# # Batch-sized input and output transfers, with parts of the setup and per-head instruction order rearranged on three engines

A Trainium2 kernel in raw Bass, reviewed for correctness before it was run.

## The reference

~~~python
import numpy as np
import jax
import jax.numpy as jnp
def _softmax(x, axis=-1):
    return jax.nn.softmax(x, axis=axis)
def _gelu(x):
    return jax.nn.gelu(x, approximate=True)
def _silu(x):
    return jax.nn.silu(x)
def _sigmoid(x):
    return jax.nn.sigmoid(x)
def _layernorm(x, axis=-1, eps=1e-05):
    m = jnp.mean(x, axis=axis, keepdims=True)
    v = jnp.var(x, axis=axis, keepdims=True)
    return (x - m) / jnp.sqrt(v + eps)
def _scatter_add(tgt, idx, src, axis=0):
    return tgt.at[idx].add(src)
def _segment_sum(src, seg, n):
    return jax.ops.segment_sum(src, seg, n)
kernel_name = 'mk_prb_d1_jaxref_r8_7717f1'
def setup_inputs(seed: int=0):
    np.random.seed(seed)
    _w = jnp.asarray
    def _L0_attn_setup():
        import jax, jax.numpy as jnp
        import numpy as np
        EPS_NORM = 1e-05
        EPS_L2 = 1e-06
        CHUNK = 128
        def _short_conv(x, w):
            K = w.shape[1]
            T = x.shape[1]
            xp = jnp.pad(x, ((0, 0), (K - 1, 0), (0, 0)))
            y = sum((xp[:, i:i + T, :] * w[:, i] for i in range(K)))
            return jax.nn.silu(y)
        def _l2norm(x):
            return x * jax.lax.rsqrt(jnp.sum(x * x, axis=-1, keepdims=True) + EPS_L2)
        def _kda_scan(q, k, v, gk, beta):
            B, T, H, Dk = q.shape
            Dv = v.shape[-1]
            NC = T // CHUNK
            def c4(x):
                return jnp.transpose(x.reshape(B, NC, CHUNK, H, x.shape[-1]), (1, 2, 0, 3, 4))
            qc, kc, vc, gc = (c4(q), c4(k), c4(v), c4(gk))
            bc = jnp.transpose(beta.reshape(B, NC, CHUNK, H), (1, 2, 0, 3))
            def step(S, inp):
                q_t, k_t, v_t, g_t, b_t = inp
                S = S * jnp.exp(g_t)[..., None]
                err = v_t - jnp.einsum('bhk,bhkv->bhv', k_t, S)
                S = S + b_t[..., None, None] * (k_t[..., None] * err[..., None, :])
                o_t = jnp.einsum('bhk,bhkv->bhv', q_t, S)
                return (S, o_t)
            @jax.checkpoint
            def chunk_fn(S, xs):
                return jax.lax.scan(step, S, xs)
            S0 = jnp.zeros((B, H, Dk, Dv), q.dtype)
            _, o = jax.lax.scan(chunk_fn, S0, (qc, kc, vc, gc, bc))
            return jnp.transpose(o.reshape(T, B, H, Dv), (1, 0, 2, 3))
        def _forward(hidden_states, q_w, k_w, v_w, q_conv_w, k_conv_w, v_conv_w, f_w1, f_w2, b_w, A_log, dt_bias, g_w1, g_w2, g_b2, o_norm_w, o_w):
            B, T, D = hidden_states.shape
            H = A_log.shape[0]
            Dv = o_norm_w.shape[0]
            Dk = q_w.shape[1] // H
            q = _short_conv(hidden_states @ q_w, q_conv_w).reshape(B, T, H, Dk)
            k = _short_conv(hidden_states @ k_w, k_conv_w).reshape(B, T, H, Dk)
            v = _short_conv(hidden_states @ v_w, v_conv_w).reshape(B, T, H, Dv)
            g = (hidden_states @ f_w1 @ f_w2).reshape(B, T, H, Dk)
            gk = -jnp.exp(A_log)[:, None] * jax.nn.softplus(g + dt_bias.reshape(H, Dk))
            beta = jax.nn.sigmoid(hidden_states @ b_w)
            q = _l2norm(q) * Dk ** (-0.5)
            k = _l2norm(k)
            o = _kda_scan(q, k, v, gk, beta)
            gate = (hidden_states @ g_w1 @ g_w2 + g_b2).reshape(B, T, H, Dv)
            o = o * jax.lax.rsqrt(jnp.mean(o * o, axis=-1, keepdims=True) + EPS_NORM) * o_norm_w
            o = o * jax.nn.sigmoid(gate)
            return o.reshape(B, T, H * Dv) @ o_w
        key = jax.random.key(seed)
        B, T, D = (2, 512, 256)
        H, Dk, Dv = (16, 128, 128)
        KD, VD = (H * Dk, H * Dv)
        Kc = 4
        ks = jax.random.split(key, 16)
        s = 0.02
        n = lambda kk, sh: jax.random.normal(kk, sh, jnp.float32) * s
        return dict(hidden_states=jax.random.normal(ks[0], (B, T, D), jnp.float32), q_w=n(ks[1], (D, KD)), k_w=n(ks[2], (D, KD)), v_w=n(ks[3], (D, VD)), q_conv_w=n(ks[4], (KD, Kc)), k_conv_w=n(ks[5], (KD, Kc)), v_conv_w=n(ks[6], (VD, Kc)), f_w1=n(ks[7], (D, Dv)), f_w2=n(ks[8], (Dv, KD)), b_w=n(ks[9], (D, H)), A_log=jnp.log(jax.random.uniform(ks[10], (H,), jnp.float32, 1.0, 16.0)), dt_bias=jnp.zeros((KD,), jnp.float32), g_w1=n(ks[11], (D, Dv)), g_w2=n(ks[12], (Dv, VD)), g_b2=jnp.zeros((VD,), jnp.float32), o_norm_w=jnp.ones((Dv,), jnp.float32), o_w=n(ks[13], (VD, D)))
    _L0_attn_in = _L0_attn_setup()
    def _L0_ffn_setup():
        import jax, jax.numpy as jnp
        import numpy as np
        HIDDEN = 256
        INTER = 1024
        SCALE = 64.0
        def fwht(x):
            orig_shape = x.shape
            n = orig_shape[-1]
            x = x.reshape(-1, n)
            h = 1
            while h < n:
                x = x.reshape(-1, n // (2 * h), 2, h)
                a, b = (x[:, :, 0, :], x[:, :, 1, :])
                x = jnp.stack([a + b, a - b], axis=2).reshape(-1, n)
                h *= 2
            return (x / jnp.sqrt(jnp.asarray(n, x.dtype))).reshape(orig_shape)
        key = jax.random.key(seed)
        ks = jax.random.split(key, 8)
        inp = jax.random.normal(ks[0], (4, 256, HIDDEN), dtype=jnp.float32)
        SU_ug = jnp.where(jax.random.bernoulli(ks[1], 0.5, (HIDDEN,)), 1.0, -1.0).astype(jnp.float32)
        SU_dp = jnp.where(jax.random.bernoulli(ks[2], 0.5, (INTER,)), 1.0, -1.0).astype(jnp.float32)
        Wscale_ug = jax.random.uniform(ks[3], (2 * INTER,), jnp.float32, 0.5, 1.5)
        Wscale_dp = jax.random.uniform(ks[4], (HIDDEN,), jnp.float32, 0.5, 1.5)
        W_up = jax.random.normal(ks[5], (INTER, HIDDEN), dtype=jnp.float32) * 0.02
        W_gate = jax.random.normal(ks[6], (INTER, HIDDEN), dtype=jnp.float32) * 0.02
        W_down = jax.random.normal(ks[7], (HIDDEN, INTER), dtype=jnp.float32) * 0.02
        return {'input': inp, 'SU_ug': SU_ug, 'SU_dp': SU_dp, 'Wscale_ug': Wscale_ug, 'Wscale_dp': Wscale_dp, 'W_up': W_up, 'W_gate': W_gate, 'W_down': W_down}
    _L0_ffn_in = _L0_ffn_setup()
    _d = {'L0_attn_hidden_states': _L0_attn_in['hidden_states'], 'L0_attn_q_w': _L0_attn_in['q_w'], 'L0_attn_k_w': _L0_attn_in['k_w'], 'L0_attn_v_w': _L0_attn_in['v_w'], 'L0_attn_q_conv_w': _L0_attn_in['q_conv_w'], 'L0_attn_k_conv_w': _L0_attn_in['k_conv_w'], 'L0_attn_v_conv_w': _L0_attn_in['v_conv_w'], 'L0_attn_f_w1': _L0_attn_in['f_w1'], 'L0_attn_f_w2': _L0_attn_in['f_w2'], 'L0_attn_b_w': _L0_attn_in['b_w'], 'L0_attn_A_log': _L0_attn_in['A_log'], 'L0_attn_dt_bias': _L0_attn_in['dt_bias'], 'L0_attn_g_w1': _L0_attn_in['g_w1'], 'L0_attn_g_w2': _L0_attn_in['g_w2'], 'L0_attn_g_b2': _L0_attn_in['g_b2'], 'L0_attn_o_norm_w': _L0_attn_in['o_norm_w'], 'L0_attn_o_w': _L0_attn_in['o_w'], 'L0_ffn_SU_ug': _L0_ffn_in['SU_ug'], 'L0_ffn_SU_dp': _L0_ffn_in['SU_dp'], 'L0_ffn_Wscale_ug': _L0_ffn_in['Wscale_ug'], 'L0_ffn_Wscale_dp': _L0_ffn_in['Wscale_dp'], 'L0_ffn_W_up': _L0_ffn_in['W_up'], 'L0_ffn_W_gate': _L0_ffn_in['W_gate'], 'L0_ffn_W_down': _L0_ffn_in['W_down']}
    _x0 = _d['L0_attn_hidden_states']
    _d['L0_attn_hidden_states'] = jax.random.normal(jax.random.fold_in(jax.random.key(seed), 1), (2, 512, 256), dtype=_x0.dtype)
    del _x0
    return _d
def reference(L0_attn_hidden_states, L0_attn_q_w, L0_attn_k_w, L0_attn_v_w, L0_attn_q_conv_w, L0_attn_k_conv_w, L0_attn_v_conv_w, L0_attn_f_w1, L0_attn_f_w2, L0_attn_b_w, L0_attn_A_log, L0_attn_dt_bias, L0_attn_g_w1, L0_attn_g_w2, L0_attn_g_b2, L0_attn_o_norm_w, L0_attn_o_w, L0_ffn_SU_ug, L0_ffn_SU_dp, L0_ffn_Wscale_ug, L0_ffn_Wscale_dp, L0_ffn_W_up, L0_ffn_W_gate, L0_ffn_W_down):
    def _L0_attn_ref(hidden_states, q_w, k_w, v_w, q_conv_w, k_conv_w, v_conv_w, f_w1, f_w2, b_w, A_log, dt_bias, g_w1, g_w2, g_b2, o_norm_w, o_w):
        import jax, jax.numpy as jnp
        import numpy as np
        EPS_NORM = 1e-05
        EPS_L2 = 1e-06
        CHUNK = 128
        def _short_conv(x, w):
            K = w.shape[1]
            T = x.shape[1]
            xp = jnp.pad(x, ((0, 0), (K - 1, 0), (0, 0)))
            y = sum((xp[:, i:i + T, :] * w[:, i] for i in range(K)))
            return jax.nn.silu(y)
        def _l2norm(x):
            return x * jax.lax.rsqrt(jnp.sum(x * x, axis=-1, keepdims=True) + EPS_L2)
        def _kda_scan(q, k, v, gk, beta):
            B, T, H, Dk = q.shape
            Dv = v.shape[-1]
            NC = T // CHUNK
            def c4(x):
                return jnp.transpose(x.reshape(B, NC, CHUNK, H, x.shape[-1]), (1, 2, 0, 3, 4))
            qc, kc, vc, gc = (c4(q), c4(k), c4(v), c4(gk))
            bc = jnp.transpose(beta.reshape(B, NC, CHUNK, H), (1, 2, 0, 3))
            def step(S, inp):
                q_t, k_t, v_t, g_t, b_t = inp
                S = S * jnp.exp(g_t)[..., None]
                err = v_t - jnp.einsum('bhk,bhkv->bhv', k_t, S)
                S = S + b_t[..., None, None] * (k_t[..., None] * err[..., None, :])
                o_t = jnp.einsum('bhk,bhkv->bhv', q_t, S)
                return (S, o_t)
            @jax.checkpoint
            def chunk_fn(S, xs):
                return jax.lax.scan(step, S, xs)
            S0 = jnp.zeros((B, H, Dk, Dv), q.dtype)
            _, o = jax.lax.scan(chunk_fn, S0, (qc, kc, vc, gc, bc))
            return jnp.transpose(o.reshape(T, B, H, Dv), (1, 0, 2, 3))
        def _forward(hidden_states, q_w, k_w, v_w, q_conv_w, k_conv_w, v_conv_w, f_w1, f_w2, b_w, A_log, dt_bias, g_w1, g_w2, g_b2, o_norm_w, o_w):
            B, T, D = hidden_states.shape
            H = A_log.shape[0]
            Dv = o_norm_w.shape[0]
            Dk = q_w.shape[1] // H
            q = _short_conv(hidden_states @ q_w, q_conv_w).reshape(B, T, H, Dk)
            k = _short_conv(hidden_states @ k_w, k_conv_w).reshape(B, T, H, Dk)
            v = _short_conv(hidden_states @ v_w, v_conv_w).reshape(B, T, H, Dv)
            g = (hidden_states @ f_w1 @ f_w2).reshape(B, T, H, Dk)
            gk = -jnp.exp(A_log)[:, None] * jax.nn.softplus(g + dt_bias.reshape(H, Dk))
            beta = jax.nn.sigmoid(hidden_states @ b_w)
            q = _l2norm(q) * Dk ** (-0.5)
            k = _l2norm(k)
            o = _kda_scan(q, k, v, gk, beta)
            gate = (hidden_states @ g_w1 @ g_w2 + g_b2).reshape(B, T, H, Dv)
            o = o * jax.lax.rsqrt(jnp.mean(o * o, axis=-1, keepdims=True) + EPS_NORM) * o_norm_w
            o = o * jax.nn.sigmoid(gate)
            return o.reshape(B, T, H * Dv) @ o_w
        return _forward(hidden_states, q_w, k_w, v_w, q_conv_w, k_conv_w, v_conv_w, f_w1, f_w2, b_w, A_log, dt_bias, g_w1, g_w2, g_b2, o_norm_w, o_w)
    def _L0_ffn_ref(input, SU_ug, SU_dp, Wscale_ug, Wscale_dp, W_up, W_gate, W_down):
        import jax, jax.numpy as jnp
        import numpy as np
        HIDDEN = 256
        INTER = 1024
        SCALE = 64.0
        def fwht(x):
            orig_shape = x.shape
            n = orig_shape[-1]
            x = x.reshape(-1, n)
            h = 1
            while h < n:
                x = x.reshape(-1, n // (2 * h), 2, h)
                a, b = (x[:, :, 0, :], x[:, :, 1, :])
                x = jnp.stack([a + b, a - b], axis=2).reshape(-1, n)
                h *= 2
            return (x / jnp.sqrt(jnp.asarray(n, x.dtype))).reshape(orig_shape)
        n = SU_ug.shape[0]
        x = input.reshape(-1, n)
        x = fwht(x * SU_ug) / SCALE
        x_up = x @ W_up.T * (Wscale_ug[:INTER] * SCALE)
        x_gate = x @ W_gate.T * (Wscale_ug[INTER:] * SCALE)
        x = jax.nn.silu(x_gate) * x_up
        x = fwht(x * SU_dp) / SCALE
        x = x @ W_down.T * (Wscale_dp * SCALE)
        return x.reshape(input.shape)
    x = L0_attn_hidden_states
    xn = _layernorm(x, axis=-1)
    x = x + _L0_attn_ref(xn, L0_attn_q_w, L0_attn_k_w, L0_attn_v_w, L0_attn_q_conv_w, L0_attn_k_conv_w, L0_attn_v_conv_w, L0_attn_f_w1, L0_attn_f_w2, L0_attn_b_w, L0_attn_A_log, L0_attn_dt_bias, L0_attn_g_w1, L0_attn_g_w2, L0_attn_g_b2, L0_attn_o_norm_w, L0_attn_o_w) + _L0_ffn_ref(xn, L0_ffn_SU_ug, L0_ffn_SU_dp, L0_ffn_Wscale_ug, L0_ffn_Wscale_dp, L0_ffn_W_up, L0_ffn_W_gate, L0_ffn_W_down)
    return x
_drawn_inputs = setup_inputs
def setup_inputs(seed=0):
    import zlib
    import numpy as np
    out = dict(_drawn_inputs(seed))
    spreads = {'L0_attn_dt_bias': (0.0, 2.0), 'L0_attn_g_b2': (0.0, 0.8), 'L0_attn_o_norm_w': (1.0, 0.6)}
    factors = {'L0_attn_q_w': 8.0,
     'L0_attn_k_w': 8.0,
     'L0_attn_v_w': 8.0,
     'L0_attn_q_conv_w': 8.0,
     'L0_attn_k_conv_w': 8.0,
     'L0_attn_v_conv_w': 8.0,
     'L0_attn_f_w1': 8.0,
     'L0_attn_f_w2': 8.0,
     'L0_attn_b_w': 8.0,
     'L0_attn_A_log': 8.0,
     'L0_attn_g_w1': 8.0,
     'L0_attn_g_w2': 8.0,
     'L0_attn_o_w': 8.0,
     'L0_ffn_Wscale_ug': 3.96,
     'L0_ffn_Wscale_dp': 5.509}
    for name, (base, spread) in spreads.items():
        noise = np.random.default_rng([zlib.crc32(name.encode()), seed]).standard_normal(out[name].shape)
        drawn = base * np.exp(spread * noise) if base else spread * noise
        out[name] = jnp.asarray(drawn.astype(out[name].dtype))
    for name, factor in factors.items():
        out[name] = (out[name] * factor).astype(out[name].dtype)
    return out
~~~

## The kernel before

This version passed the check below.

Parts that the change does not touch are left out, as marked.

~~~python
from contextlib import ExitStack
import numpy as np
import concourse.bass as bass
from concourse import mybir
F32 = mybir.dt.float32
U32 = mybir.dt.uint32
ALU = mybir.AluOpType
ACT = mybir.ActivationFunctionType
AX_X = mybir.AxisListType.X
P = 128
BATCH, SEQ, D = 2, 512, 256
HEADS = 16
TOK = BATCH * SEQ
NCH = TOK // P
CPB = SEQ // P
KT = D // P
INTER = 1024
FT = INTER // P
TAPS = 4
LEVELS = 7
LOW = 3
SUB = 1 << LOW
HIGH = LEVELS - LOW
C_MASK = 2 * P
C_SPREAD = C_MASK + 64 * LEVELS
C_BLOCK = C_SPREAD + SUB * P
C_STEP = C_BLOCK + P // SUB
CST_COLS = C_STEP + SUB
EPS_LN, EPS_L2, EPS_NORM = 1e-5, 1e-6, 1e-5
A_Q, A_K, A_F2, A_C = 0, KT * P, 2 * KT * P, 2 * KT * P + P
A_COLS = A_C + 16
B_V, B_G2, B_C = 0, KT * P, KT * P + P
B_COLS = B_C + 16
SUB_STEPS = 4 + 2 * (SUB - 1)
SC_PER_HEAD = LEVELS + 2
PJ_PREP, PJ_LEVEL, PJ_SCAN = 5, 3, 3
# ... lines 37 to 42 left out
def setup_block(nc, io, sb, ps, names):
    sem = {n: names.enter_context(nc.semaphore("setup_" + n)) for n in (
        "x_loaded", "const_loaded", "ffn_const_loaded", "small_w_loaded", "up_loaded", "gate_loaded", "down_loaded",
        "stats", "moments", "var", "rstd", "xn", "xn_T", "xn_T_copied", "signed_x", "x_mixed", "x_had", "x_had_copied",
        "w_scaled", "shared", "shared_copied", "beta_exp", "beta_step", "w_mixed", "w_had", "w_down_ready", "wdp_scaled",
        "gate_up", "silu", "y_ready", "down", "acc_ready", "hw_ready")}
    acc, xnT, lv, kq = sb["acc"], sb["xnT"], sb["lv"], sb["kq"]
    cst, ffc, small = sb["cst"], sb["oT"], sb["o_raw"]
    hadamard, ident = cst[:, 0:P], cst[:, P:2 * P]
# ... lines 52 to 58 left out
    wd = [kq[0], kq[1]]
    silu_t = [sb["q"], sb["a"]]
    su_ug, su_dp, wsc, wdp = ffc[:, 0:2], ffc[:, 2:10], ffc[:, 10:26], ffc[:, 32:288]
    wsc16, wdp32 = ffc[:, 288:304], ffc[:, 304:560]
    f_w1 = small[:, 0:256].rearrange("p (k n) -> p k n", k=KT)
    g_w1 = small[:, 256:512].rearrange("p (k n) -> p k n", k=KT)
    b_w = small[:, 512:544].rearrange("p (k n) -> p k n", k=KT)
    beta_tmp = small[:, 544:672]
    beta_tmp2 = small[:, 672:800]
    stats = [sb["v"][:, 16 * c:16 * c + 6] for c in range(NCH)]
    moments = [sb["v"][:, 128 + 4 * c:128 + 4 * c + 2] for c in range(NCH)]
    var_eps, rstd_all = sb["v"][:, 192:192 + NCH], sb["v"][:, 208:208 + NCH]
    rstd = [rstd_all[:, c:c + 1] for c in range(NCH)]
    def xn_tile(c):
        return xn[c // 4][:, (c % 4) * D:(c % 4 + 1) * D]
    with nc.Block() as block:
        @block.sync
        def _(sp):
            for c in range(NCH):
                sp.dma_start(acc[:, c, :], io["x"][c * P:(c + 1) * P, :]).then_inc(sem["x_loaded"], 16)
            sp.dma_start(cst[:, :], io["consts"]).then_inc(sem["const_loaded"], 16)
            sp.dma_start(sb["hw"][:, :], io["o_norm_w"]).then_inc(sem["const_loaded"], 16)
            sp.dma_start(small[:, 0:544], io["small_w"]).then_inc(sem["small_w_loaded"], 16)
            sp.dma_start(w_gate, io["w_gate"]).then_inc(sem["gate_loaded"], 16)
            sp.dma_start(w_up, io["w_up"]).then_inc(sem["up_loaded"], 16)
        @block.gpsimd
        def _(pool):
            pool.wait_ge(sem["var"], NCH)
            pool.tensor_tensor(rstd_all, var_eps, sb["powers"][:, 0:NCH], ALU.pow).then_inc(sem["rstd"], 1)
        @block.scalar
        def _(act):
            act.dma_start(ffc[:, 0:288], io["ffn_consts"]).then_inc(sem["ffn_const_loaded"], 16)
            act.dma_start(wd[0][:, :], io["w_down"]).then_inc(sem["down_loaded"], 16)
            for c in range(NCH):
                act.wait_ge(sem["xn_T"], c + 1)
                act.activation(xnT[:, :, c * P:(c + 1) * P],
                               ps[:, 512 * c:512 * c + 2 * P].rearrange("p (k t) -> p k t", k=KT),
                               ACT.Copy).then_inc(sem["xn_T_copied"], 1)
            for n, dst in enumerate((sb["f1T"], sb["g1T"])):
                act.wait_ge(sem["shared"], n + 1)
                act.activation(dst[:, :], ps[:, 1024 * n:1024 * n + 1024], ACT.Copy).then_inc(sem["shared_copied"], 1)
            act.wait_ge(sem["shared"], 3)
            act.activation(beta_tmp, ps[:, 2048:2176], ACT.Exp, scale=-1.0).then_inc(sem["beta_exp"], 1)
            for k in range(KT):
                act.wait_ge(sem["x_had"], k + 1)
                act.activation(x_had[:, k, :], ps[:, 1024 * k:1024 * (k + 1)], ACT.Copy).then_inc(sem["x_had_copied"], 1)
            act.wait_ge(sem["w_scaled"], 1)
            for f in range(FT):
                act.wait_ge(sem["gate_up"], f + 1)
                if f >= 2:
                    act.wait_ge(sem["y_ready"], f - 1)
                act.activation(silu_t[f % 2][:, :], ps[:, 2048 * (f % 2):2048 * (f % 2) + 1024], ACT.Silu,
                               scale=wsc16[:, FT + f:FT + f + 1]).then_inc(sem["silu"], 1)
        @block.vector
        def _(dve):
            for c in range(NCH):
                dve.wait_ge(sem["x_loaded"], 16 * NCH)
                dve.bn_stats(stats[c], acc[:, c, :]).then_inc(sem["stats"], 1)
            for c in range(NCH):
                dve.wait_ge(sem["stats"], c + 1)
                dve.bn_aggr(moments[c], stats[c]).then_inc(sem["moments"], 1)
            for c in range(NCH):
                dve.wait_ge(sem["moments"], c + 1)
                dve.tensor_scalar(var_eps[:, c:c + 1], moments[c][:, 1:2], EPS_LN, None, ALU.add)\
                   .then_inc(sem["var"], 1)
            for c in range(NCH):
                dve.wait_ge(sem["rstd"], 1)
                dve.tensor_scalar(xn_tile(c), acc[:, c, :], moments[c][:, 0:1], rstd[c], ALU.subtract,
                                  ALU.mult).then_inc(sem["xn"], 1)
            dve.wait_ge(sem["ffn_const_loaded"], 16)
            dve.tensor_scalar(wsc16, wsc, float(D) ** -0.5, None, ALU.mult).then_inc(sem["w_scaled"], 1)
            dve.tensor_scalar(wdp32, wdp, float(INTER) ** -0.5, None, ALU.mult).then_inc(sem["wdp_scaled"], 1)
            dve.wait_ge(sem["const_loaded"], 32)
            dve.tensor_scalar(sb["hw"][:, :], sb["hw"][:, :], 0.5, None, ALU.mult).then_inc(sem["hw_ready"], 1)
            dve.wait_ge(sem["xn_T_copied"], NCH)
            for k in range(KT):
                dve.tensor_scalar(signed[k][:, :], xnT[:, k, :], su_ug[:, k:k + 1], None, ALU.mult)\
                   .then_inc(sem["signed_x"], 1)
            dve.wait_ge(sem["signed_x"], 2)
            for k, op in enumerate((ALU.add, ALU.subtract)):
                dve.tensor_tensor(mixed[k][:, :], signed[0][:, :], signed[1][:, :], op).then_inc(sem["x_mixed"], 1)
            dve.wait_ge(sem["beta_exp"], 1)
            dve.tensor_scalar(beta_tmp2, beta_tmp, 1.0, None, ALU.add).then_inc(sem["beta_step"], 1)
            dve.wait_ge(sem["beta_step"], 1)
            dve.reciprocal(beta_tmp, beta_tmp2).then_inc(sem["beta_step"], 1)
            dve.wait_ge(sem["beta_step"], 2)
            dve.tensor_copy(sb["beta"][:, :].rearrange("p (h c) -> p h c", c=NCH),
                            beta_tmp.rearrange("p (c h) -> p h c", h=HEADS)).then_inc(sem["beta_step"], 1)
            dve.wait_ge(sem["down_loaded"], 16)
            for n in range(3):
                s = 256 << n
                a = wd[n % 2][:, :].rearrange("p (n two s) -> p n two s", two=2, s=s)
                b = wd[(n + 1) % 2][:, :].rearrange("p (n two s) -> p n two s", two=2, s=s)
                wait(dve, sem["w_mixed"], 2 * n)
                for half, op in enumerate((ALU.add, ALU.subtract)):
                    dve.tensor_tensor(b[:, :, half, :], a[:, :, 0, :], a[:, :, 1, :], op).then_inc(sem["w_mixed"], 1)
            dve.wait_ge(sem["w_had"], 1)
            dve.wait_ge(sem["wdp_scaled"], 1)
            for f in range(FT):
                dve.scalar_tensor_tensor(wd[0][:, D * f:D * f + D], ps[:, 2048 + D * f:2048 + D * f + D],
                                         su_dp[:, f:f + 1], wdp32, ALU.mult, ALU.mult).then_inc(sem["w_down_ready"], 1)
            for f in range(FT):
                dve.wait_ge(sem["silu"], f + 1)
                dve.scalar_tensor_tensor(y[:, f, :], ps[:, 2048 * (f % 2) + 1024:2048 * (f % 2) + 2048],
                                         wsc16[:, f:f + 1], silu_t[f % 2][:, :], ALU.mult, ALU.mult)\
                   .then_inc(sem["y_ready"], 1)
            for g in range(NCH // 2):
                dve.wait_ge(sem["down"], g + 1)
                dve.tensor_tensor(acc[:, 2 * g:2 * g + 2, :], acc[:, 2 * g:2 * g + 2, :],
                                  ps[:, 512 * g:512 * g + 512].rearrange("p (c d) -> p c d", c=2), ALU.add)\
                   .then_inc(sem["acc_ready"], 1)
            dve.wait_ge(sem["acc_ready"], NCH // 2)
            dve.wait_ge(sem["beta_step"], 3)
            dve.wait_ge(sem["hw_ready"], 1)
        @block.tensor
        def _(pe):
# ... lines 175 to 183 left out
            for n, w in enumerate((f_w1, g_w1)):
                for b in range(BATCH):
                    for k in range(KT):
                        last = pe.matmul(ps[:, 1024 * n + SEQ * b:1024 * n + SEQ * (b + 1)], w[:, k, :],
                                         xnT[:, k, SEQ * b:SEQ * (b + 1)], start=(k == 0), stop=(k == KT - 1))
                last.then_inc(sem["shared"], 1)
            for c in range(NCH):
                for k in range(KT):
                    last = pe.matmul(ps[:, 2048 + HEADS * c:2048 + HEADS * (c + 1)], xnT[:, k, c * P:(c + 1) * P],
                                     b_w[:, k, :], start=(k == 0), stop=(k == KT - 1))
            last.then_inc(sem["shared"], 1)
            for k in range(KT):
                pe.wait_ge(sem["x_mixed"], k + 1)
                pe.wait_ge(sem["shared_copied"], k + 1)
                for b in range(BATCH):
                    last = pe.matmul(ps[:, 1024 * k + SEQ * b:1024 * k + SEQ * (b + 1)], hadamard,
                                     mixed[k][:, SEQ * b:SEQ * (b + 1)], start=True, stop=True)
                last.then_inc(sem["x_had"], 1)
            pe.wait_ge(sem["w_mixed"], 6)
            pe.wait_ge(sem["beta_exp"], 1)
            for n in range(4):
                last = pe.matmul(ps[:, 2048 + 512 * n:2048 + 512 * (n + 1)], hadamard,
# ... lines 206 to 210 left out
            for f in range(FT):
# ... lines 212 to 215 left out
                for n, w in enumerate((w_gate, w_up)):
                    at = 2048 * (f % 2) + 1024 * n
                    for b in range(BATCH):
                        for k in range(KT):
                            last = pe.matmul(ps[:, at + SEQ * b:at + SEQ * (b + 1)], w[:, k, P * f:P * (f + 1)],
                                             x_had[:, k, SEQ * b:SEQ * (b + 1)], start=(k == 0), stop=(k == KT - 1))
                last.then_inc(sem["gate_up"], 1)
            pe.wait_ge(sem["y_ready"], FT)
# ... lines 224 to 229 left out
def heads_block(nc, io, sb, ps, names):
    def new(*ns):
        for n in ns:
            sem[n] = names.enter_context(nc.semaphore(n))
# ... lines 234 to 302 left out
    def pj_before(i, n):
        if isinstance(i, int):
            if i == -1:
                return n
            if i == 0:
                return PJ_PREP + n
            if i == HEADS:
                return pj_before(HEADS - 1, 0) + PJ_LEVEL + PJ_SCAN + n
        full = PJ_PREP + PJ_LEVEL + PJ_SCAN
        return (i - 1) * full + (2 * PJ_PREP + PJ_LEVEL + n)
    def step(h, l, half):
        return 2 * (HIGH * h + l - LOW) + half + 1
    def iterations(eng, body):
        body(-1, (0, 0), None, None)
        body(0, (0, 1), (0, 0), None)
        body(1, (1, 0), (0, 1), (0, 0))
        body(2, (1, 1), (1, 0), (0, 1))
        with eng.Fori(1, HEADS // 2 - 1) as g:
            body(2 * g + 1, (g + 1, 0), (g, 1), (g, 0))
            body(2 * g + 2, (g + 1, 1), (g + 1, 0), (g, 1))
        body(HEADS - 1, None, (HEADS // 2 - 1, 1), (HEADS // 2 - 1, 0))
        body(HEADS, None, None, (HEADS // 2 - 1, 1))
    def num(head):
        return 2 * head[0] + head[1]
    with nc.Block() as block:
        @block.sync
        def _(sp):
            def loads(i, b, m, s):
                def known(value):
                    return value if isinstance(value, int) else sp.snap(value)
                def counts(h):
                    return bass.ds(known(h * P), P), known(h - 1), known(h + 1)
                ready_b = counts(num(b)) if b else None
                ready_m = counts(num(m)) if m else None
                if b:
                    at, used, _ = ready_b
                    wait(sp, sem["a_scale"], used)
                    wait(sp, sem["g_proj"], used)
                    wait(sp, sem["k_silu"], used)
                    wait(sp, sem["z_relu"], used)
                    sp.dma_start(wa[b[1]][:, :], io["rows_a"][at, :]).then_inc(sem[f"a_rows_loaded{b[1]}"], 16)
                if m:
                    at, used, after = ready_m
                    wait(sp, sem["gate_ready"], used)
                    wait(sp, sem["v_silu"], used)
                    sp.dma_start(wb[m[1]][:, :], io["rows_b"][at, :]).then_inc(sem[f"b_rows_loaded{m[1]}"], 16)
                    wait(sp, sem["v_proj"], after)
                    sp.dma_start(wc[m[1]][:, :], io["o_w"][at, :]).then_inc(sem[f"c_rows_loaded{m[1]}"], 16)
            iterations(sp, loads)
            sp.wait_ge(sem["acc_added"], 2 * HEADS)
            for c in range(NCH):
                sp.dma_start(io["out"][c * P:(c + 1) * P, :], acc[:, c, :]).then_inc(sem["stored"], 16)
            sp.wait_ge(sem["stored"], 16 * NCH)
        @block.gpsimd
        def _(pool):
            for l in range(LOW, LEVELS):
                pool.memset(at_b[l], 0.0).then_inc(sem["zeroed"], 1)
                pool.memset(x_b[l], 0.0).then_inc(sem["zeroed"], 1)
            pool.memset(at_low, 0.0).then_inc(sem["zeroed"], 1)
            def body(i, b, m, s):
                def query_root():
                    pool.wait_ge(sem["ssq_step"], num(b) + 1)
                    wait(pool, sem["rq_ready"], 2 * (num(b) - 1))
                    pool.tensor_tensor(rq[b[1]], ssq_e, inv_root, ALU.pow).then_inc(sem["rq_root"], 1)
                def key_root():
                    pool.wait_ge(sem["ssk_step"], 2 * num(b) + 1)
                    wait(pool, sem["vn_ready"], num(b) - 1)
                    pool.tensor_tensor(nk[b[1]], ssk_e, root, ALU.pow).then_inc(sem["nk_root"], 1)
                def output_root():
                    pool.wait_ge(sem["norm_step"], 4 * num(s) + 3)
                    pool.tensor_tensor(rr, ms, inv_root, ALU.pow).then_inc(sem["norm_root"], 1)
# ... lines 374 to 427 left out
        def _(pe):
            def body(i, b, m, s):
                use = [0]
                hb, hm, hs = (num(x) if x else None for x in (b, m, s))
                def take_pj():
                    wait(pe, sem["pj_free"], pj_before(i, use[0]))
# ... lines 434 to 460 left out
                def spread():
# ... lines 462 to 472 left out
                    last.then_inc(sem["spread_ready"], 1)
                def turn_t(l):
                    for n in range(BATCH):
                        if l == LOW:
# ... lines 477 to 624 left out
                if m:
                    turn_t(3)
                    scores(6)
                if s:
# ... lines 629 to 631 left out
                if s:
                    scan_u(3)
                if m:
                    r_product(3)
                if s:
                    scan_out(3)
                if m:
                    turn_t(4)
                    turn_v()
                    x_product(4)
                    r_product(4)
                    turn_keys()
                    turn_t(5)
                    x_product(5)
                if s:
                    turn_o()
                if m:
                    r_product(5)
                if s:
                    out_product(0)
                if m:
                    turn_t(6)
                    x_product(6)
                if s:
                    out_product(1)
                if m:
                    r_product(6)
            iterations(pe, body)
        @block.scalar
        def _(act):
            def body(i, b, m, s):
                hb, hm, hs = (num(x) if x else None for x in (b, m, s))
                def out_of_pj(name, dst, w, buf, h):
                    act.wait_ge(sem[name + "_proj"], h + 1)
                    act.activation(dst[:, :], pj, ACT.Copy, scale=w).then_inc(sem[name + "_tap0"], 1)
                    act.activation(buf, pj, ACT.Copy).then_inc(sem[name + "_raw"], 1)
                    act.wait_ge(sem[name + "_raw"], h + 1)
                    act.sem_inc(sem["pj_free"], 1)
                def q_out():
                    wait(act, sem["scaled"], 23 * (hb - 1) + 2)
# ... lines 672 to 721 left out
                def u_out(c):
                    act.wait_ge(sem["u_ready"], 4 * hs + c + 1)
                    wait(act, sem["o_ready"], 4 * hs + c)
                    wait(act, sem["ds_ready"], 3 * hs + min(c, CPB - 1))
                    act.activation(u_s[:, :], seq_b, ACT.Copy).then_inc(sem["ub_ready"], 1)
                def o_out(c):
                    act.wait_ge(sem["o_ready"], 4 * hs + c + 1)
                    if c == 0:
                        wait(act, sem["oT_ready"], hs)
                    act.activation(o_raw[:, :].rearrange("p (b c v) -> p b c v", b=BATCH, c=CPB)[:, :, c, :],
                                   seq_b.rearrange("p (b v) -> p b v", b=BATCH), ACT.Copy)\
                       .then_inc(sem["o_copied"], 1)
                def o_square():
# ... lines 735 to 737 left out
                def spread_out():
                    act.wait_ge(sem["spread_ready"], hm + 1)
                    wait(act, sem["sub_step"], SUB_STEPS * hm)
                    act.activation(bc, spread_p, ACT.Copy).then_inc(sem["bc_ready"], 1)
                def t_out(l):
                    for n in range(BATCH):
                        act.wait_ge(sem["tt_ready"], step(hm, l, n))
                        wait(act, sem["x_ready"], step(hm, l - 1, n))
                        act.activation(packed(by_chunk(t_c)[:, n * CPB:(n + 1) * CPB, :], l),
                                       chunk_halves(tt_p[n].rearrange("p (c i) -> p c i", c=CPB), l, 0), ACT.Copy)\
                           .then_inc(sem["tc_ready"], 1)
                def x_out(l):
                    for n in range(BATCH):
                        act.wait_ge(sem["x_ready"], step(hm, l, n))
                        if isinstance(hm, int) and hm == 0 and l == LOW:
                            act.wait_ge(sem["zeroed"], 2 * HIGH + 1)
                        wait(act, sem["r_prod"], step(hm - 1, l, n))
                        act.activation(chunk_halves(x_b[l][:, n * CPB:(n + 1) * CPB, :], l, 0),
                                       packed(x_p[n].rearrange("p (c i) -> p c i", c=CPB), l), ACT.Copy)\
                           .then_inc(sem["xb_ready"], 1)
                def keys_out():
# ... lines 759 to 785 left out
                    square(k_s[b[1]], sem["k_sq"], sem["k_silu"], (sem["ssq_ready"], hb + 1))
                if s:
                    u_out(2)
                if m:
                    silu("v", v_s, hm)
                if b:
                    decay_abs()
                if s:
                    o_out(2)
                if m:
                    t_out(3)
                    x_out(3)
                if s:
                    u_out(3)
                if b:
                    decay_exp()
                if s:
                    o_out(3)
                    o_square()
                if m:
                    t_out(4)
                    x_out(4)
                if b:
                    decay_ln()
                if m:
                    t_out(5)
                    x_out(5)
                    keys_out()
                if b:
                    decay_out()
                if m:
                    t_out(6)
                    x_out(6)
            iterations(act, body)
        @block.vector
        def _(dve):
            def body(i, b, m, s):
                hb, hm, hs = (num(x) if x else None for x in (b, m, s))
                def conv(name, dst, src, w, at, h, ns):
                    for n in ns:
                        if n == 1:
                            dve.wait_ge(sem[name + "_tap0"], h + 1)
                            dve.wait_ge(sem[name + "_raw"], h + 1)
                        else:
                            dve.wait_ge(sem[name + "_taps"], 3 * h + n - 1)
                        y = dst[:, :].rearrange("p (b t) -> p b t", b=BATCH)[:, :, n:]
                        x = src.rearrange("p (b t) -> p b t", b=BATCH)[:, :, 0:SEQ - n]
                        dve.scalar_tensor_tensor(y, x, w[:, at + TAPS - 1 - n:at + TAPS - n], y, ALU.mult, ALU.add)\
                           .then_inc(sem[name + "_taps"], 1)
                def query_factors():
                    p = m[1]
                    dve.wait_ge(sem["rq_root"], hm + 1)
                    wait(dve, sem["norm_step"], 4 * (hm - 1))
                    dve.tensor_scalar(rqd[p], rq[p], float(P) ** -0.5, None, ALU.mult).then_inc(sem["rq_ready"], 1)
                    dve.wait_ge(sem["rq_ready"], 2 * hm + 1)
                    dve.scalar_tensor_tensor(rq2[p], rqd[p], 1.0 / P, rqd[p], ALU.mult, ALU.mult)\
# ... lines 842 to 875 left out
                def gather_low():
                    dve.wait_ge(sem["at_low_ready"], LOW * (hm + 1))
                    wait(dve, sem["spread_ready"], hm)
                    dve.tensor_reduce(atc[:, :, 0:SUB], at_low.rearrange("p c (n i) -> p c i n", i=SUB), AX_X,
                                      ALU.add).then_inc(sem["atc_ready"], 1)
                def substitute(ns):
                    if ns[0] == 0:
                        dve.wait_ge(sem["bc_ready"], hm + 1)
# ... lines 884 to 919 left out
                def next_state(c):
# ... lines 921 to 925 left out
                    else:
                        for n in range(BATCH):
                            cc = n * CPB + c
                            dve.scalar_tensor_tensor(nxt[:, n * P:(n + 1) * P], state[c % 2][:, n * P:(n + 1) * P],
                                                     totc[s[1]][:, cc:cc + 1], seq_a[:, n * P:(n + 1) * P],
                                                     ALU.mult, ALU.add).then_inc(sem["s_ready"], 1)
                def query_sums():
                    dve.wait_ge(sem["ssq_ready"], hb + 1)
                    wait(dve, sem["rq_root"], hb)
                    dve.tensor_scalar(ssq_e, pj[:, 0:NCH], EPS_L2, None, ALU.add).then_inc(sem["ssq_step"], 1)
                    dve.wait_ge(sem["ssq_step"], hb + 1)
                    dve.sem_inc(sem["pj_free"], 1)
                def key_sums():
                    dve.wait_ge(sem["ssk_ready"], hb + 1)
                    wait(dve, sem["nk_root"], hb)
                    dve.tensor_scalar(ssk_e, pj[:, 0:NCH], EPS_L2, None, ALU.add).then_inc(sem["ssk_step"], 1)
                    dve.wait_ge(sem["ssk_step"], 2 * hb + 1)
                    dve.sem_inc(sem["pj_free"], 1)
                    dve.reciprocal(ci[b[1]], ssk_e).then_inc(sem["ssk_step"], 1)
                    dve.wait_ge(sem["ssk_step"], 2 * hb + 2)
                    wait(dve, sem["spread_ready"], hb)
                    dve.tensor_tensor(atc[:, :, SUB], ci[b[1]], beta[:, bass.ds(hb * NCH, NCH)], ALU.mult)\
                       .then_inc(sem["c_ready"], 1)
                def gate():
                    dve.wait_ge(sem["gate_tanh"], 2 * hm + 2)
                    dve.tensor_scalar(g_sig[m[1]][:, :], g_sig[m[1]][:, :], hw[:, 0:1], hw[:, 0:1], ALU.mult,
                                      ALU.add).then_inc(sem["gate_ready"], 1)
                def relu_of_z():
                    dve.wait_ge(sem["z_abs"], hb + 1)
# ... lines 955 to 957 left out
                    dve.sem_inc(sem["pj_free"], 1)
                def one_plus_x():
                    dve.wait_ge(sem["z_exp"], hb + 1)
                    dve.tensor_scalar(d[0][:, :], d[1][:, :], 1.0, None, ALU.add).then_inc(sem["z_w"], 1)
                    dve.wait_ge(sem["z_w"], hb + 1)
                    dve.scalar_tensor_tensor(d[1][:, :], d[0][:, :], 1.0, d[1][:, :], ALU.subtract, ALU.subtract)\
                       .then_inc(sem["z_step"], 1)
                def minus_softplus():
                    dve.wait_ge(sem["z_ln"], hb + 1)
                    dve.wait_ge(sem["z_step"], 3 * hb + 1)
# ... lines 968 to 979 left out
                def norm_sums():
                    dve.wait_ge(sem["o_sq"], hs + 1)
                    dve.tensor_reduce(sso, by_chunk(oT[:, :]), AX_X, ALU.add).then_inc(sem["norm_step"], 1)
                    dve.wait_ge(sem["norm_step"], 4 * hs + 1)
                    dve.wait_ge(sem["rq_ready"], 2 * hs + 2)
                    wait(dve, sem["norm_root"], hs)
                    dve.tensor_tensor(ms, sso, rq2[s[1]], ALU.mult).then_inc(sem["norm_step"], 1)
                    dve.wait_ge(sem["norm_step"], 4 * hs + 2)
                    dve.tensor_scalar(ms, ms, EPS_NORM, None, ALU.add).then_inc(sem["norm_step"], 1)
                def normalize():
                    dve.wait_ge(sem["norm_root"], hs + 1)
# ... lines 991 to 1000 left out
                def add_out(half):
                    dve.wait_ge(sem["out_ready"], 2 * hs + half + 1)
                    part = acc[:, 4 * half:4 * half + 4, :]
                    dve.tensor_tensor(part, part, pj.rearrange("p (c d) -> p c d", c=4), ALU.add)\
                       .then_inc(sem["acc_added"], 1)
                    dve.wait_ge(sem["acc_added"], 2 * hs + half + 1)
                    dve.sem_inc(sem["pj_free"], 1)
                if m:
# ... lines 1009 to 1018 left out
                    level_masks(1)
                if b:
                    conv("k", k_s[b[1]], raw[1], wa[b[1]], A_C + 4, hb, (1,))
                if s:
                    right_side(1)
                if b:
                    conv("k", k_s[b[1]], raw[1], wa[b[1]], A_C + 4, hb, (2,))
                if m:
                    level_masks(2)
                    gather_low()
                if b:
                    conv("k", k_s[b[1]], raw[1], wa[b[1]], A_C + 4, hb, (3,))
                if m:
                    level_masks(3)
                    conv("v", v_s, raw[0], wb[m[1]], B_C, hm, (1,))
                    substitute((0, 1))
                if s:
                    next_state(1)
                if m:
                    substitute((2, 3, 4, 5, 6))
                if b:
                    query_sums()
                if m:
                    level_masks(4)
                if s:
                    right_side(2)
                if b:
                    key_sums()
                if m:
                    conv("v", v_s, raw[0], wb[m[1]], B_C, hm, (2, 3))
                    gate()
                    level_masks(5)
                if b:
                    relu_of_z()
                if s:
                    next_state(2)
                if m:
                    level_masks(6)
                if s:
                    right_side(3)
                if m:
                    update_r(3)
                    scaled_v()
                if b:
                    one_plus_x()
                if s:
                    norm_sums()
                if m:
                    update_r(4)
                if s:
                    normalize()
                if b:
                    minus_softplus()
                if s:
                    gated()
                if m:
                    update_r(5)
                if s:
                    add_out(0)
                    add_out(1)
                if m:
                    update_r(6)
            iterations(dve, body)
def build(nc, io):
    with ExitStack() as ctx:
        def buf(name, cols):
            return ctx.enter_context(nc.sbuf_tensor(name, [P, cols], F32))
        def pair(name, cols):
            return [buf(f"{name}{n}", cols) for n in range(2)]
        sb = {
            "xnT": ctx.enter_context(nc.sbuf_tensor("xnT", [P, KT, TOK], F32)),
            "acc": ctx.enter_context(nc.sbuf_tensor("acc", [P, NCH, D], F32)),
            "f1T": buf("f1T", TOK), "g1T": buf("g1T", TOK),
            "lv": buf("level_matrices", 14 * TOK),
            "k": pair("k", TOK), "kq": pair("kq", 2 * TOK), "aq": pair("aq", TOK), "r_t": pair("r_t", TOK),
            "k_hat": pair("k_hat", TOK), "vn": pair("vn", TOK), "g_sig": pair("g_sig", TOK),
# ... lines 1095 to 1097 left out
            "d": [buf(f"d{n}", TOK) for n in range(4)],
            "state": pair("state", BATCH * P), "rhs": buf("rhs", BATCH * P), "u": buf("u", BATCH * P),
            "wa": pair("wa", A_COLS), "wb": pair("wb", B_COLS), "wc": pair("wc", D),
            "cst": buf("cst", CST_COLS), "beta": buf("beta", P), "hw": buf("hw", 1),
            "ones": buf("ones", 2), "tiny": buf("tiny", 178), "powers": buf("powers", 2 * NCH),
        }
        ps = ctx.enter_context(nc.psum_tensor("ps", [P, 4096], F32))
        fills_set = ctx.enter_context(nc.semaphore("fills_set"))
# ... lines 1106 to 1108 left out
        nc.gpsimd.wait_ge(fills_set, 3)
        setup_block(nc, io, sb, ps, ctx)
        heads_block(nc, io, sb, ps, ctx)
def shape_constants():
    h = np.ones((1, 1), np.float32)
    while h.shape[0] < P:
        h = np.block([[h, h], [h, -h]])
    cols = [h, np.eye(P, dtype=np.float32)]
    j = np.arange(P)[:, None]
    for l in range(LEVELS):
        i = np.array([n for n in range(P) if n >> l & 1])[None, :]
        cols.append(((j >> (l + 1) == i >> (l + 1)) & (j >> l & 1 == 0)).astype(np.float32))
    i = np.arange(P)[None, :]
    for m in range(SUB):
        cols.append(((j // SUB == i // SUB) & (j % SUB == m)).astype(np.float32))
    cols.append((j // SUB == np.arange(P // SUB)[None, :]).astype(np.float32))
    cols.append((j % SUB == np.arange(SUB)[None, :]).astype(np.float32))
    return np.ascontiguousarray(np.concatenate(cols, 1), np.float32)
def kernel(**inputs):
# ... lines 1128 to 1133 left out
    def by_head(w):
        return w.reshape(KT, P, HEADS, P).transpose(2, 1, 0, 3).reshape(HEADS, P, KT * P)
    def rank(w):
        return w.reshape(P, HEADS, P).transpose(1, 0, 2)
    def per_channel(w):
        return w.reshape(HEADS, P, -1)
    def fill(n):
        return np.zeros((HEADS, P, n), np.float32)
    a_log = np.broadcast_to(g[at + "A_log"][:, None, None], (HEADS, P, 1))
    arrays = {
        "x": g[at + "hidden_states"].reshape(TOK, D),
# ... lines 1145 to 1147 left out
        "ffn_consts": np.concatenate([
            g[ff + "SU_ug"].reshape(KT, P).T, g[ff + "SU_dp"].reshape(FT, P).T,
            g[ff + "Wscale_ug"].reshape(2 * FT, P).T, np.zeros((P, 6), np.float32),
            np.broadcast_to(g[ff + "Wscale_dp"][None, :], (P, D))], 1),
        "w_up": k_tiles(g[ff + "W_up"].T), "w_gate": k_tiles(g[ff + "W_gate"].T),
        "w_down": g[ff + "W_down"].T.reshape(FT, P, D).transpose(1, 0, 2).reshape(P, FT * D),
        "rows_a": np.concatenate([by_head(g[at + "q_w"]), by_head(g[at + "k_w"]), rank(g[at + "f_w2"]),
                                  per_channel(g[at + "q_conv_w"]), per_channel(g[at + "k_conv_w"]),
                                  per_channel(g[at + "dt_bias"]), a_log, fill(6)], 2).reshape(HEADS * P, A_COLS),
        "rows_b": np.concatenate([by_head(g[at + "v_w"]), rank(g[at + "g_w2"]), per_channel(g[at + "v_conv_w"]),
                                  per_channel(g[at + "g_b2"]), fill(11)], 2).reshape(HEADS * P, B_COLS),
# ... lines 1159 to 1162 left out
    for name, v in arrays.items():
        v = np.ascontiguousarray(v)
        feed["in_" + name] = v
        io[name] = nc.dram_tensor("in_" + name, v.shape, F32, kind="ExternalInput").ap()
    io["out"] = nc.dram_tensor("out", [TOK, D], F32, kind="ExternalOutput").ap()
# ... lines 1168 to 1171 left out
~~~

## The change

The change moves `x` in and `out` back with one DMA per batch in place of one per 128-token chunk, and starts storing the first batch as soon as its last head has been added. It also rearranges independent work within the programs of PE, ACT and DVE. The beta steps go behind the down-weight mixing, the query sums go ahead of most of the substitution, and the level transposes and R updates go ahead of output and decay work. The aim is that the chain of level products, the critical path of a head, waits less for side work, with the arithmetic unchanged.

~~~diff
--- before.py
+++ after.py
@@ -73,10 +73,12 @@
         return xn[c // 4][:, (c % 4) * D:(c % 4 + 1) * D]
     with nc.Block() as block:
         @block.sync
         def _(sp):
-            for c in range(NCH):
-                sp.dma_start(acc[:, c, :], io["x"][c * P:(c + 1) * P, :]).then_inc(sem["x_loaded"], 16)
+            for n in range(BATCH):
+                sp.dma_start(acc[:, n * CPB:(n + 1) * CPB, :],
+                             io["x"][n * SEQ:(n + 1) * SEQ, :].rearrange("(c p) d -> p c d", p=P))\
+                  .then_inc(sem["x_loaded"], 16)
             sp.dma_start(cst[:, :], io["consts"]).then_inc(sem["const_loaded"], 16)
             sp.dma_start(sb["hw"][:, :], io["o_norm_w"]).then_inc(sem["const_loaded"], 16)
             sp.dma_start(small[:, 0:544], io["small_w"]).then_inc(sem["small_w_loaded"], 16)
             sp.dma_start(w_gate, io["w_gate"]).then_inc(sem["gate_loaded"], 16)
@@ -111,9 +113,9 @@
                                scale=wsc16[:, FT + f:FT + f + 1]).then_inc(sem["silu"], 1)
         @block.vector
         def _(dve):
             for c in range(NCH):
-                dve.wait_ge(sem["x_loaded"], 16 * NCH)
+                dve.wait_ge(sem["x_loaded"], 16 * BATCH)
                 dve.bn_stats(stats[c], acc[:, c, :]).then_inc(sem["stats"], 1)
             for c in range(NCH):
                 dve.wait_ge(sem["stats"], c + 1)
                 dve.bn_aggr(moments[c], stats[c]).then_inc(sem["moments"], 1)
@@ -136,23 +138,23 @@
                    .then_inc(sem["signed_x"], 1)
             dve.wait_ge(sem["signed_x"], 2)
             for k, op in enumerate((ALU.add, ALU.subtract)):
                 dve.tensor_tensor(mixed[k][:, :], signed[0][:, :], signed[1][:, :], op).then_inc(sem["x_mixed"], 1)
-            dve.wait_ge(sem["beta_exp"], 1)
-            dve.tensor_scalar(beta_tmp2, beta_tmp, 1.0, None, ALU.add).then_inc(sem["beta_step"], 1)
-            dve.wait_ge(sem["beta_step"], 1)
-            dve.reciprocal(beta_tmp, beta_tmp2).then_inc(sem["beta_step"], 1)
-            dve.wait_ge(sem["beta_step"], 2)
-            dve.tensor_copy(sb["beta"][:, :].rearrange("p (h c) -> p h c", c=NCH),
-                            beta_tmp.rearrange("p (c h) -> p h c", h=HEADS)).then_inc(sem["beta_step"], 1)
             dve.wait_ge(sem["down_loaded"], 16)
             for n in range(3):
                 s = 256 << n
                 a = wd[n % 2][:, :].rearrange("p (n two s) -> p n two s", two=2, s=s)
                 b = wd[(n + 1) % 2][:, :].rearrange("p (n two s) -> p n two s", two=2, s=s)
                 wait(dve, sem["w_mixed"], 2 * n)
                 for half, op in enumerate((ALU.add, ALU.subtract)):
                     dve.tensor_tensor(b[:, :, half, :], a[:, :, 0, :], a[:, :, 1, :], op).then_inc(sem["w_mixed"], 1)
+            dve.wait_ge(sem["beta_exp"], 1)
+            dve.tensor_scalar(beta_tmp2, beta_tmp, 1.0, None, ALU.add).then_inc(sem["beta_step"], 1)
+            dve.wait_ge(sem["beta_step"], 1)
+            dve.reciprocal(beta_tmp, beta_tmp2).then_inc(sem["beta_step"], 1)
+            dve.wait_ge(sem["beta_step"], 2)
+            dve.tensor_copy(sb["beta"][:, :].rearrange("p (h c) -> p h c", c=NCH),
+                            beta_tmp.rearrange("p (c h) -> p h c", h=HEADS)).then_inc(sem["beta_step"], 1)
             dve.wait_ge(sem["w_had"], 1)
             dve.wait_ge(sem["wdp_scaled"], 1)
             for f in range(FT):
                 dve.scalar_tensor_tensor(wd[0][:, D * f:D * f + D], ps[:, 2048 + D * f:2048 + D * f + D],
@@ -348,12 +350,13 @@
                     sp.dma_start(wb[m[1]][:, :], io["rows_b"][at, :]).then_inc(sem[f"b_rows_loaded{m[1]}"], 16)
                     wait(sp, sem["v_proj"], after)
                     sp.dma_start(wc[m[1]][:, :], io["o_w"][at, :]).then_inc(sem[f"c_rows_loaded{m[1]}"], 16)
             iterations(sp, loads)
-            sp.wait_ge(sem["acc_added"], 2 * HEADS)
-            for c in range(NCH):
-                sp.dma_start(io["out"][c * P:(c + 1) * P, :], acc[:, c, :]).then_inc(sem["stored"], 16)
-            sp.wait_ge(sem["stored"], 16 * NCH)
+            for n in range(BATCH):
+                sp.wait_ge(sem["acc_added"], 2 * HEADS - 1 + n)
+                sp.dma_start(io["out"][n * SEQ:(n + 1) * SEQ, :].rearrange("(c p) d -> p c d", p=P),
+                             acc[:, n * CPB:(n + 1) * CPB, :]).then_inc(sem["stored"], 16)
+            sp.wait_ge(sem["stored"], 16 * BATCH)
         @block.gpsimd
         def _(pool):
             for l in range(LOW, LEVELS):
                 pool.memset(at_b[l], 0.0).then_inc(sem["zeroed"], 1)
@@ -646,12 +649,13 @@
                 if s:
                     turn_o()
                 if m:
                     r_product(5)
+                if m:
+                    turn_t(6)
                 if s:
                     out_product(0)
                 if m:
-                    turn_t(6)
                     x_product(6)
                 if s:
                     out_product(1)
                 if m:
@@ -800,22 +804,24 @@
                 if b:
                     decay_exp()
                 if s:
                     o_out(3)
+                if m:
+                    t_out(4)
+                if s:
                     o_square()
                 if m:
-                    t_out(4)
                     x_out(4)
                 if b:
                     decay_ln()
                 if m:
                     t_out(5)
                     x_out(5)
                     keys_out()
+                    t_out(6)
                 if b:
                     decay_out()
                 if m:
-                    t_out(6)
                     x_out(6)
             iterations(act, body)
         @block.vector
         def _(dve):
@@ -1033,13 +1039,12 @@
                     conv("v", v_s, raw[0], wb[m[1]], B_C, hm, (1,))
                     substitute((0, 1))
                 if s:
                     next_state(1)
+                if b:
+                    query_sums()
                 if m:
                     substitute((2, 3, 4, 5, 6))
-                if b:
-                    query_sums()
-                if m:
                     level_masks(4)
                 if s:
                     right_side(2)
                 if b:
@@ -1058,22 +1063,21 @@
                     right_side(3)
                 if m:
                     update_r(3)
                     scaled_v()
+                if s:
+                    norm_sums()
+                if m:
+                    update_r(4)
                 if b:
                     one_plus_x()
                 if s:
-                    norm_sums()
-                if m:
-                    update_r(4)
-                if s:
                     normalize()
+                    gated()
+                if m:
+                    update_r(5)
                 if b:
                     minus_softplus()
-                if s:
-                    gated()
-                if m:
-                    update_r(5)
                 if s:
                     add_out(0)
                     add_out(1)
                 if m:
~~~

## The check

The check is the build for the chip, then a run in the instruction-level simulator with its race detector on. The run must end, and the outputs must be finite and agree with the reference within bounds. The ways it can end:

A. it passes
B. a data race: two accesses to the same memory (SBUF, PSUM or DRAM) that nothing orders, a PSUM bank conflict among them
C. a semaphore race: a wait that different increments can meet, or an increment or clear that is not ordered with a wait and can change what the wait sees
D. deadlock or hang: instructions wait on each other for ever, whether the build finds the cycle, the simulator stops, or the run times out
E. NaN or inf turns up in an output or on the way
F. wrong values: finite, but they differ from the reference by more than the check allows
G. a read of memory that was never written or still holds another tile's data, or an access out of bounds
H. the build refuses the kernel: no space, an operand or instruction that the hardware rules do not allow, or a check of the builder such as low-precision accumulation
I. the chip stops the program with an error

## The review, before the run

**Input load.** Two DMAs add 16 each to `x_loaded`, and the wait is `16 * BATCH` = 32, the full total, so a partial sum of both cannot release it. The Trainium skill (DMA: Bandwidth & Descriptors) says only the full count means the data has landed. Source `(c p) d -> p c d` and destination `acc[:, n * CPB:(n + 1) * CPB, :]` are both [128, 4, 256], and chunk c still holds tokens 128c to 128c+127.

**Output store.** `add_out(half)` increments `acc_added` once per half. For head 15, half 0 brings it to 2·15+1 = 31 and half 1 to 32. The store waits `2 * HEADS - 1 + n`, so 31 for chunks 0–3 and 32 for chunks 4–7. DVE waits on its own increment before the second add, so 31 can only mean that half 0 is finished. The add still running touches `acc[:, 4:8, :]`, disjoint from the first store. `stored` totals 32 and is awaited at 32.

**Setup, beta moved.** The mixing uses `kq[0]` and `kq[1]`; beta uses `o_raw` columns 544:800 and `beta`. ACT's `beta_exp` depends on `shared`, not on DVE's mixing. PE still waits on `w_mixed` 6 and `beta_exp` 1 before overwriting PSUM columns from 2048. `beta_step` 3 is still awaited at the block's end. There is no cycle and no lost wait.

**`query_sums` ahead of `substitute((2, ...))`.** The danger is PE or ACT needing the rest of the substitution before producing `ssq_ready`. ACT squares q before `square(k_s...)`, which itself waits on `ssq_ready`; the visible consumer chain of the substitution, PE `turn_t(3)` and ACT `t_out(3)`, comes later. `level_masks(4)` and `right_side(2)` already followed `query_sums`, so nothing before the sums can depend on them. `spread_out` waits only for the previous head's `sub_step`. The early `pj_free` follows its read.

**Level chain.**
- DVE is now `update_r(3)`, `scaled_v`, `norm_sums`, `update_r(4)`, `one_plus_x`, `normalize`, `gated`, `update_r(5)`, `minus_softplus`, `add_out`.
- ACT is `t_out(4)`, `o_square`, `x_out(4)`, `decay_ln`, `t_out(5)`, `x_out(5)`, `keys_out`, `t_out(6)`, `decay_out`, `x_out(6)`.
- `norm_sums` needs `o_square`, behind `t_out(4)`. That needs PE `turn_t(4)`, which needs at most `update_r(3)`. Closed.
- `update_r(4)` needs `x_out(4)`, before `decay_ln`, so delaying `one_plus_x` past it makes no cycle. `decay_ln` then gets `z_w`.
- `turn_o` follows `normalize`; `gated` and `update_r(5)` follow. `turn_t(6)` needs `update_r(5)`, which no longer sits behind `minus_softplus`. `out_product(0)` comes next, with `gated` already issued.
- `t_out(6)` needs `turn_t(6)`; `decay_out` needs `minus_softplus`, which needs only the earlier `z_ln` and `z_step`. Closed.

**Buffers in flight.** `t_out(6)` keeps its wait on `x_ready` at level 5 before overwriting `t_c`. PE's `turn_t(6)` still follows `x_product(5)` and `r_product(5)`, as the earlier levels do. `turn_t` writes `tt_p`, so the order of `pj` uses, and hence `pj_before`, is unchanged. `d[0]` and `d[1]` live longer, but ACT still reaches `decay_out` before the next trip.

**Same-engine order.** The Trainium skill (VectorE: DVE Perf Modes) warns that program order alone does not make a read after write safe on DVE. The visible moved functions carry their own waits (`z_w`, `norm_step`, `ssq_step`, `beta_step`) and do not lean on a neighbour's.

**Edge trips.** Bodies −1, 0, 15 and 16 drop the b, m or s parts consistently; the new order has no cross-part wait that these trips leave unmet.

**Numerics.** Formulas, dtypes and operands are unchanged.

**Least trusted.** The hidden waits in PE `turn_t` and in the Pool body: one that relied on an old neighbour's order would show as a race or a hang. Pool's `output_root` cannot sit behind `minus_softplus`, because `normalize` already preceded it before the change.

Chances: A 86%, B 5%, C 2%, D 4%, E 0.5%, F 1%, G 0.5%, H 0.7%, I 0.3%.

Forecast: A.

## The result

The version passed the check.

## Which parts matter

Each of these was run through the same check:

- the change without its part at lines 77 to 115 (from `for c in range(NCH):`) of the kernel before: passed the check
- the change without its part at lines 140 to 355 (from `dve.wait_ge(sem["beta_exp"], 1)`) of the kernel before: passed the check
- the change without its part at lines 650 to 653 (from `if s:`) of the kernel before: passed the check

## Why

The version passed, and so did three versions each lacking one part of the change: the batched load with its wait, the beta move with the batched store, and the PE move of `turn_t(6)`. None of these parts, taken out alone, is needed for the rest to pass the check. The ACT and DVE reordering inside a head was run only as part of these versions, never taken out.

**Input load.** Two transfers each add 16 to `x_loaded`, and DVE waits for `16 * BATCH`, which is 32, the whole total. Had the wait stayed at `16 * NCH`, which is 128, DVE would have waited for ever. A wait for 16 could have been met by pieces of both transfers. Neither slip was run.

**Output store.** `add_out` adds one to `acc_added` per half. After heads 0 to 14 the count is 30, so head 15 brings it to 31 and then 32. The wait `2 * HEADS - 1 + n` asks for 31 for `acc[:, 0:4, :]` and 32 for `acc[:, 4:8, :]`. The add that may still run at 31 touches only the second region. A base of `2 * HEADS - 2` would have let the first store read while head 15's first add was still open (not run).

**Beta.** The block uses `o_raw` columns and `beta`, while the mixing uses `kq[0]` and `kq[1]`. `beta_exp` comes from ACT after `shared`, which PE raises without waiting for the mixing. PE's `pe.wait_ge(sem["beta_exp"], 1)` still guards the PSUM columns from 2048, and DVE still waits for `beta_step` 3 before the block ends.

**ACT and DVE within a head.** ACT now runs `t_out(4)` before `o_square`. DVE runs `update_r(3)`, then `norm_sums`, which waits for `o_sq`. So `norm_sums` must stay behind `update_r(3)`. If it were ahead, DVE would wait for ACT's `o_square`, ACT would stand at `t_out(4)` waiting for PE's `turn_t(4)`, and PE would want the result of `update_r(3)`, further down DVE. That last link lies in lines left out, and this order was not run.

**Decay work.** `one_plus_x` raises `z_step`, and `minus_softplus` waits for `3 * hb + 1`. Both are on DVE, and `one_plus_x` still comes first; the opposite order would have made DVE wait for itself (not run). `minus_softplus` also waits for `z_ln`, from ACT's decay work ahead of `t_out(5)`, while `decay_out` now stands behind `t_out(6)`. Thus, by the order shown, nothing ACT must do before `z_ln` in a trip depends on that trip's `update_r(5)` or later.

**PE.** `turn_t(6)` moves ahead of `out_product(0)` and stays behind `turn_o` and `r_product(5)`. `t_out(6)` keeps its wait on `x_ready` for level 5 before it overwrites `t_c`. The run with the old PE order beside the new ACT and DVE orders also passed, so either place passes this check.

**Query sums.** `query_sums` now runs after `substitute((0, 1))` and before the rest. It closes no cycle as long as `ssq_ready` for head `hb` does not need the later substitution steps of the same trip, which belong to head `hm`. The producer is in lines left out; the pass shows that the program got through, but not which wait ensures it.

The evidence does not show the bodies of `turn_t`, the update functions or most of the Pool program, so the chains through them are inferred from order and from the pass.

## On a chip

The Trainium skill (DMA: Bandwidth & Descriptors) says that data has landed only at the full semaphore count, which the 32 of `x_loaded` and of `stored` both are, so the new transfers do not rely on a partial count. Whether the reordering saves time on a chip, and whether any unseen wait matters under chip timing, rests on nothing shown.

## The review in hindsight

The forecast was right. The deciding steps were the counts: 32 for `x_loaded`, and 31 and 32 for `acc_added` with the two halves of `acc` kept apart. Following the level chain across engines was also needed, since a moved wait can close a cycle without any buffer changing. The review placed `norm_sums` behind `o_square` behind `t_out(4)` behind `update_r(3)`, a new link between ACT and DVE.

One weakness is real though harmless. Steps such as "`turn_t(6)` needs `update_r(5)`" and "`decay_ln` then gets `z_w`" are stated as fact, though the waits they name lie in lines left out. The review admits this for `turn_t` and Pool under its least trusted places, but not for `decay_ln`.

## What to carry to other kernels

When several transfers are merged into fewer, recount every wait on their semaphore against the new total. When one store becomes several staged ones, check that each count proves the bytes it sends are finished and that the work still open lies elsewhere. When work is reordered on several in-order engines, take each moved wait, find its producer on the other engine, and list what that producer now stands behind. Two moves can be coupled: here `t_out(4)` before `o_square` on ACT passed beside a DVE order that keeps `norm_sums` after `update_r(3)`.
